# A change to a kernel

A Trainium2 kernel in raw Bass. Each change is traced through the code before it is run; then its result is given, and at the end why.

## The inputs

The reference program's inputs, by name, type and shape:

~~~text
x: float32 [8, 512, 256]
ctx_1024: float32 [8, 512, 256]
mask_BxS2_bf1: bool [8, 512]
L0_attn_W_q: float32 [256, 256]
L0_attn_W_k: float32 [256, 256]
L0_attn_W_v: float32 [256, 256]
L0_attn_W_g: float32 [256, 256]
L0_attn_W_o: float32 [256, 256]
L0_attn_log_decay: float32 [256]
L0_xattn_Wq: float32 [256, 1024]
L0_xattn_bq: float32 [1024]
L0_xattn_Wk: float32 [256, 1024]
L0_xattn_bk: float32 [1024]
L0_xattn_Wv: float32 [256, 1024]
L0_xattn_bv: float32 [1024]
L0_xattn_Wo: float32 [1024, 256]
L0_xattn_bo: float32 [256]
L0_ffn_fast_b: float32 [16, 16]
L0_ffn_w_fc: float32 [1024, 256]
L0_ffn_w_proj: float32 [256, 1024]
L0_ffn_u: float32 [1024, 16]
L0_ffn_v: float32 [16, 256]
L0_ffn_gate: float32 []
~~~

## The kernel

This version passes the check below. Parts that the changes do not touch are left out, as marked.

~~~python
from contextlib import ExitStack
import concourse.bass as bass
from concourse import mybir
ACT = mybir.ActivationFunctionType
ALU = mybir.AluOpType
AX = mybir.AxisListType
F32 = mybir.dt.float32
F32R = mybir.dt.float32r
F16 = mybir.dt.float16
BF16 = mybir.dt.bfloat16
U8 = mybir.dt.uint8
P = 128
B, T, D = 8, 512, 256
DK = D // P
NT = T // P
CHUNK = 32
HEADS, DH = 16, 64
HD = HEADS * DH
PAIRS = HEADS // 2
HALF = PAIRS // 2
HID = 1024
HK = HID // P
# ... lines 23 to 26 left out
SCALE = DH ** -0.5
def split_matmul(pe, out, terms):
    n = len(terms)
    for i, (lh, ll, rh, rl) in enumerate(terms):
        pe.matmul(out, lh, rh, start=(i == 0), stop=False)
        pe.matmul(out, lh, rl, start=False, stop=False)
        mm = pe.matmul(out, ll, rh, start=False, stop=(i == n - 1))
    return mm
def full_matmul(pe, out, terms):
    for i, (l, r) in enumerate(terms):
        mm = pe.matmul(out, l, r, start=(i == 0), stop=(i == len(terms) - 1))
    return mm
def f32(ap):
    return ap.bitcast(F32)
def batch_cols(dram, b):
    v = dram.rearrange("(k p) (b t) -> b p k t", p=P, t=T)
    if isinstance(b, int):
        return v[b]
    return v[bass.ds(b, 1)].rearrange("b p k t -> (b p) k t")
def row_of(dram, b):
    return dram[b:b + 1, :] if isinstance(b, int) else dram[bass.ds(b, 1), :]
def decoder_layer(nc, a, out):
    x1_dram = nc.dram_tensor("x1_scratch", [D, B * T], F32, kind="Internal").ap()
    y2_dram = nc.dram_tensor("y2_scratch", [D, B * T], F32, kind="Internal").ap()
    with ExitStack() as whole:
        def sb(ctx, name, shape, dt):
            return ctx.enter_context(nc.sbuf_tensor(name, shape, dt))
        def sem(name):
            return whole.enter_context(nc.semaphore(name))
# ... lines 56 to 62 stand in the diff
        c["pscale"] = sb(whole, "pscale", [P, DK], F32)
        c["bq"] = sb(whole, "bq", [P, PAIRS], F32)
        c["bk"] = sb(whole, "bk", [P, PAIRS], F32)
        c["bo"] = sb(whole, "bo", [P, DK], F32)
        c["bv"] = sb(whole, "bv", [P, PAIRS], F32)
        ps = whole.enter_context(nc.psum_tensor("ps", [P, 8, T], F32))
        block = whole.enter_context(nc.Block())
        with ExitStack() as ctx:
            f = FeedForward(ctx, sb, sem, c, ps)
        with ExitStack() as attention:
            for w in ("wq", "wk", "wv"):
                c[w + "_hi"] = sb(attention, w + "_hi", [P, DK, HD], F32R)
                c[w + "_lo"] = sb(attention, w + "_lo", [P, DK, HD], F32R)
            c["raw"] = sb(attention, "raw", [P, 2, DK, T], F32)
            c["wo"] = sb(attention, "wo", [P, PAIRS, D], F32)
            with ExitStack() as ctx:
                la = linear_attention_phase(block, ctx, sb, sem, a, c, ps, x1_dram)
            with ExitStack() as ctx:
                ca = cross_attention_phase(block, ctx, sb, sem, a, c, ps, x1_dram, y2_dram, la, f)
        ffn_phase(block, f, ca, c, sem, y2_dram, out)
class Tail:
    pass
class FeedForward:
    RH = 4
    def __init__(self, ctx, sb, named_sem, c, ps):
        def sem(name):
            return named_sem("c_" + name)
# ... lines 90 to 115 left out
        self.HIDDEN = [ps[:, i, :] for i in (5, 6, 1, 2)]
        self.STAT2_FIRST, self.STAT2, self.STAT3 = ps[:, 2, :], ps[:, 0, :], ps[:, 3, :]
        self.OUT = (ps[:, 4, :], ps[:, 7, :])
# ... lines 119 to 122 left out
    def weights_hi(self, act):
        for k in range(DK):
            act.activation(self.w_hi[:, k], self.c["wfc"][:, k], ACT.Copy).then_inc(self.w_round, 1)
# ... lines 126 to 190 left out
def linear_attention_phase(block, ctx, sb, named_sem, a, c, ps, x1_dram):
    def sem(name):
        return named_sem("a_" + name)
    la = Tail()
# ... lines 195 to 198 left out
    sq = sb(ctx, "sq_a", [P, DK, T], F32)
    og = sq
    tile_sum = sb(ctx, "tile_sum_a", [P, T], F32)
    rs = sb(ctx, "rs_a", [P, T], F32)
    x1 = sb(ctx, "x1_a", [P, DK, T], F32)
    x = sb(ctx, "x_in", [P, 2, DK, T], F32)
    og_hi = sb(ctx, "og_hi", [P, DK, T], F32R)
    og_lo = sb(ctx, "og_lo", [P, DK, T], F32R)
    w_hi, w_lo = {}, {}
    w_hi["WoT"] = sb(ctx, "WoT_l0_hi", [P, DK, D], F32R)
    w_lo["WoT"] = sb(ctx, "WoT_l0_lo", [P, DK, D], F32R)
    y = sb(ctx, "y_a", [P, DK, T], F32)
    est, inv = (sb(ctx, n + "_a", [P, T], F32) for n in ("est", "inv"))
    x_hi = sb(ctx, "x_hi", [P, 2, DK, T], F32R)
    x_lo = sb(ctx, "x_lo", [P, 2, DK, T], F32R)
    qm = sb(ctx, "qm", [P, DK, T], F32)
    gate = sb(ctx, "gate", [P, DK, T], F32)
    v = sb(ctx, "v_tok", [P, NT, D], F32)
    s = sb(ctx, "s_masked", [P, NT, P], F32)
    raw = {w: sb(ctx, w + "_l0", [P, DK, D], F32) for w in ("WvT", "Wq", "Wk", "WgT", "WoT")}
    wv = raw["WvT"]
    for w in ("M", "WgT"):
# ... lines 221 to 227 stand in the diff
    factor = sb(ctx, "factor", [P, P], F32)
    dmask = sb(ctx, "dmask", [P, P], F32)
    wpr = sb(ctx, "wpr_raw", [P, HK, D], F32)
    bT = sb(ctx, "bT", [RANK, RANK], F32)
    vr = sb(ctx, "vr", [RANK, D], F32)
    mid = sb(ctx, "mid", [RANK, D], F32)
    gt = sb(ctx, "gt", [P, 1], F32)
    psc = sb(ctx, "psc", [P, D], F32)
    above = sb(ctx, "above", [P, DK, HID], BF16)
    wabs = c["wfc"]
    qk_in, gate_w_in = sem("qk_in"), sem("gate_w_in")
    consts_in, w_in, vec_in, stage_in = sem("consts_in"), sem("w_in"), sem("vec_in"), sem("stage_in")
    setup, decay_in, sig_done = sem("setup"), sem("decay_in"), sem("sig_done")
    pow_step, m_ps, w_split = sem("pow_step"), sem("m_ps"), sem("w_split")
    stage_split, raw_in = sem("stage_split"), sem("raw_in")
    x_in, x_split = [sem("x_in_even"), sem("x_in_odd")], sem("x_split")
    qm_ps, qm_out, g_ps, g_out = sem("qm_ps"), sem("qm_out"), sem("g_ps"), sem("g_out")
    v_ps, v_out, s_ps, s_out = sem("v_ps"), sem("v_out"), sem("s_ps"), sem("s_out")
    o_ps, gate_used, og_split = sem("o_ps"), sem("gate_used"), sem("og_split")
    y_ps, y_out = sem("y_ps"), sem("y_out")
    y_sum_out, sq_sum_out = sem("y_sum_out"), sem("sq_sum_out")
    mean_ps, dev_out, sq_out, var_ps = sem("mean_ps"), sem("dev_out"), sem("sq_out"), sem("var_ps")
    est_out, rs_out, x1_out, stored = sem("est_out"), sem("rs_out"), sem("x1_out"), sem("stored")
    f_in, f_abs, f_sum = sem("f_in"), sem("f_abs"), sem("f_sum")
    f_mid_ps, f_mid = sem("f_mid_ps"), sem("f_mid")
    f_ps, f_scale, f_low_ps, f_low = sem("f_ps"), sem("f_scale"), sem("f_low_ps"), sem("f_low")
    f_above, f_below, f_step = sem("f_above"), sem("f_below"), sem("f_step")
    STAGED, CHUNKS = ("Wq", "Wk", "Wv"), 2 * DK
    QO, G, VY, S, ST = ps[:, 0:2, :], ps[:, 2:4, :], ps[:, 4:6, :], ps[:, 6, :], ps[:, 7, :]
    @block.sync
    def _(sp):
        def load_weight(w, done):
            sp.dma_start(raw[w][:], a["l0_" + w].rearrange("(k p) n -> p k n", p=P)).then_inc(done, 16)
        load_weight("Wq", qk_in)
        load_weight("Wk", qk_in)
        load_weight("WgT", gate_w_in)
        sp.dma_start(x[:, 0], batch_cols(a["xT"], 0)).then_inc(x_in[0], 16)
# ... lines 265 to 271 stand in the diff
        sp.dma_start(wpr[:], a["wprojT"].rearrange("(k p) n -> p k n", p=P)).then_inc(f_in, 16)
        sp.dma_start(bT[:], a["fast_bT"]).then_inc(f_in, 16)
        sp.dma_start(vr[:], a["v"]).then_inc(f_in, 16)
        sp.dma_start(uT[:], a["uT"]).then_inc(f_in, 16)
        sp.dma_start(gt[:], a["gate"].partition_broadcast(P)).then_inc(f_in, 16)
        sp.dma_start(c["wo"][:], a["Wo"].rearrange("(k p) n -> p k n", p=P)).then_inc(vec_in, 16)
        sp.dma_start(c["bq"][:], a["bq"]).then_inc(vec_in, 16)
        sp.dma_start(c["bk"][:], a["bk"]).then_inc(vec_in, 16)
        sp.dma_start(c["bo"][:], a["bo"]).then_inc(vec_in, 16)
        sp.dma_start(c["bv"][:], a["bv"]).then_inc(vec_in, 16)
        def load_and_store(b, par):
            sp.wait_ge(y_out, 2 * b - 2)
            sp.dma_start(x[:, par], batch_cols(a["xT"], b)).then_inc(x_in[par], 16)
            sp.wait_ge(x1_out, b - 1)
            sp.dma_start(batch_cols(x1_dram, b - 2), x1[:]).then_inc(stored, 16)
        with sp.Fori(2, B - 1, 2) as b:
            load_and_store(b, 0)
            load_and_store(b + 1, 1)
        sp.wait_ge(stage_split, 2 * CHUNKS * len(STAGED))
        sp.dma_start(c["raw"][:, 1], batch_cols(a["cT"], 0)).then_inc(raw_in, 16)
        sp.wait_ge(stored, 16)
        sp.dma_start(c["raw"][:, 0], batch_cols(x1_dram, 0)).then_inc(raw_in, 16)
# ... lines 294 to 297 left out
        la.store_last = store_last
    @block.gpsimd
    def _(pool):
# ... lines 301 to 321 left out
        for k in range(DK):
            rows = slice(k * HK // DK, (k + 1) * HK // DK)
            pool.wait_ge(f_above, DK + k + 1)
            pool.wait_ge(f_below, DK + k + 1)
            pool.tensor_tensor(c["tern"][:, rows], c["tern"][:, rows], wpr[:, rows], ALU.subtract).then_inc(f_step, 1)
    @block.scalar
    def _(act):
        act.wait_ge(setup, 3)
        act.wait_ge(decay_in, 16)
        act.activation(decay[:, 0:1], decay[:, 5:6], ACT.Sigmoid).then_inc(sig_done, 1)
        def front(b):
            act.wait_ge(g_ps, b + 1)
            if not (isinstance(b, int) and b == 0):
                act.wait_ge(gate_used, b)
            act.activation(gate[:], G, ACT.Sigmoid).then_inc(g_out, 1)
            for m in range(DK):
# ... lines 338 to 340 left out
                act.activation(qm[:, m], QO[:, m], ACT.Copy).then_inc(qm_out, 1)
# ... lines 342 to 346 left out
        def values(b):
            for n in range(2):
                act.wait_ge(v_ps, 2 * b + n + 1)
                act.activation(v[:, 2 * n:2 * n + 2], VY[:, n].rearrange("p (t n) -> p t n", n=D),
                               ACT.Copy).then_inc(v_out, 1)
# ... lines 352 to 378 left out
        la.square_last = lambda: square(B - 1)
        la.deviation_last = lambda: deviation(B - 1)
    @block.vector
    def _(dve):
        dve.memset(c["mean_w"][:], 1.0 / D).then_inc(setup, 1)
        dve.memset(c["ones_w"][:], 1.0).then_inc(setup, 1)
        dve.memset(c["eps"][:], EPS).then_inc(setup, 1)
        def split_x(b, par):
            dve.wait_ge(x_in[par], 8 * (b - par) + 16)
            if not (isinstance(b, int) and b < 2):
                dve.wait_ge(qm_ps, 2 * b - 2)
            dve.tensor_copy(x_hi[:, par], x[:, par]).then_inc(x_split, 1)
            dve.wait_ge(x_split, 2 * b + 1)
            dve.tensor_tensor(x_lo[:, par], x[:, par], f32(x_hi[:, par]), ALU.subtract).then_inc(x_split, 1)
        def split_weight(i, w, src):
            dve.tensor_copy(w_hi[w][:], src).then_inc(w_split, 1)
            dve.wait_ge(w_split, 2 * i + 1)
            dve.tensor_tensor(w_lo[w][:], src, f32(w_hi[w][:]), ALU.subtract).then_inc(w_split, 1)
        dve.wait_ge(gate_w_in, 16)
        split_weight(0, "WgT", raw["WgT"][:])
        split_x(0, 0)
        dve.wait_ge(m_ps, 1)
# ... lines 401 to 409 stand in the diff
            dve.tensor_scalar(nbit[:], bits[:, j, :], -1.0, 1.0, ALU.mult, ALU.add).then_inc(pow_step, 1)
            n += 1
            dve.wait_ge(pow_step, n)
            dve.scalar_tensor_tensor(out=factor[:], in0=bits[:, j, :], scalar=decay[:, j:j + 1],
                                     in1=nbit[:], op0=ALU.mult, op1=ALU.add).then_inc(pow_step, 1)
            dve.wait_ge(pow_step, n + 1)
            dve.tensor_tensor(dmask[:], dmask[:], factor[:], ALU.mult).then_inc(pow_step, 1)
            n += 2
            if j < 4:
                dve.tensor_tensor(decay[:, j + 1:j + 2], decay[:, j:j + 1], decay[:, j:j + 1],
                                  ALU.mult).then_inc(pow_step, 1)
                n += 1
        dve.wait_ge(pow_step, n)
        def finish_y(b, par):
            for m in range(DK):
                dve.wait_ge(y_ps, 2 * b + m + 1)
                if m == 0 and not (isinstance(b, int) and b == 0):
                    dve.wait_ge(dev_out, b)
                dve.scalar_tensor_tensor(out=y[:, m], in0=x[:, par, m], scalar=2.0, in1=VY[:, m],
                                         op0=ALU.mult, op1=ALU.add).then_inc(y_out, 1)
            dve.wait_ge(y_out, 2 * b + 2)
# ... lines 431 to 444 left out
        def mask_scores(b):
# ... lines 446 to 448 left out
            dve.tensor_tensor(s[:], S.rearrange("p (t n) -> p t n", n=P),
                              dmask[:].rearrange("p (o n) -> p o n", o=1).to_broadcast([P, NT, P]),
# ... lines 451 to 466 left out
        def gated(b):
# ... lines 468 to 473 left out
            dve.tensor_tensor(og[:], QO, gate[:], ALU.mult).then_inc(gate_used, 1)
            dve.wait_ge(gate_used, b + 1)
# ... lines 476 to 495 left out
        def compare_out(k):
            rows = slice(k * HK // DK, (k + 1) * HK // DK)
            bounds = psc[:].rearrange("p (o n) -> p o n", o=1).to_broadcast([P, HK // DK, D])
            dve.scalar_tensor_tensor(out=c["tern"][:, rows], in0=bounds, scalar=0.5, in1=wpr[:, rows],
                                     op0=ALU.mult, op1=ALU.is_lt).then_inc(f_above, 1)
            dve.wait_ge(f_above, DK + k + 1)
            dve.scalar_tensor_tensor(out=wpr[:, rows], in0=bounds, scalar=-0.5, in1=wpr[:, rows],
# ... lines 503 to 532 left out
        la.normalise = normalise
        la.finish_y_last = lambda: finish_y(B - 1, 1)
# ... lines 535 to 537 left out
        la.deviate_last = deviate_last
    @block.tensor
    def _(pe):
        pe.wait_ge(setup, 2)
        pe.wait_ge(qk_in, 32)
        for m in range(DK):
            mm = full_matmul(pe, ps[:, 0, m * D:(m + 1) * D],
                             [(raw["Wq"][:, k, m * P:(m + 1) * P], raw["Wk"][:, k, :]) for k in range(DK)])
        mm.then_inc(m_ps, 1)
# ... lines 547 to 549 left out
        def queries(b, par):
            if not (isinstance(b, int) and b == 0):
                pe.wait_ge(gate_used, b)
# ... lines 553 to 559 left out
        def gates(b, par):
# ... lines 561 to 563 left out
            for m in range(DK):
                mm = project(G[:, m], "WgT", x_hi[:, par], x_lo[:, par], m)
            mm.then_inc(g_ps, 1)
# ... lines 567 to 574 left out
        def values(b, par, tiles):
# ... lines 576 to 578 left out
            for t in tiles:
                mm = full_matmul(pe, vb[:, t], [(x[:, par, k, t * P:(t + 1) * P], wv[:, k, :]) for k in range(DK)])
                if t % 2:
                    mm.then_inc(v_ps, 1)
        def scores(b, par):
# ... lines 584 to 586 left out
            for t in range(NT):
                tok = slice(t * P, (t + 1) * P)
                mm = full_matmul(pe, S[:, tok], [(x[:, par, k, tok], qm[:, k, tok]) for k in range(DK)])
            mm.then_inc(s_ps, 1)
        def attend(b):
            pe.wait_ge(s_out, b + 1)
            pe.wait_ge(v_out, 2 * b + 2)
            for m in range(DK):
                for t in range(NT):
                    mm = pe.matmul(QO[:, m, t * P:(t + 1) * P], v[:, t, m * P:(m + 1) * P], s[:, t],
                                   start=True, stop=True)
                mm.then_inc(o_ps, 1)
# ... lines 599 to 604 left out
        values(0, 0, range(NT))
        attend(0)
        def step(b, par):
# ... lines 608 to 617 left out
            values(b, par, range(1, NT))
# ... lines 619 to 623 left out
        def scale_means():
# ... lines 625 to 630 left out
            for m in range(DK):
                mm = pe.matmul(S[:, D + 2 * m:D + 2 * m + 2], psc[:, m * P:(m + 1) * P], c["ones_w"][:, 0:2],
                               start=True, stop=True)
            mm.then_inc(f_ps, 1)
        def low_rank(k):
            pe.wait_ge(v_out, 2 * k + 6)
            for n in range(2):
                mm = pe.matmul(VY[:, n], mid[:, k * P:(k + 1) * P], uT[:, n * T:(n + 1) * T], start=True, stop=True)
            mm.then_inc(f_low_ps, 1)
# ... lines 640 to 645 left out
                scale_means()
            if b in (2, 3):
                low_rank(b - 2)
        la.outputs_last = lambda: outputs(B - 1)
        la.mean_last = lambda: mean(B - 1)
        la.variance_last = lambda: variance(B - 1)
    la.raw_in, la.vec_in, la.f_step, la.stored, la.stage_split = raw_in, vec_in, f_step, stored, stage_split
    la.qm_ps, la.g_out, la.s_out, la.gate_used, la.y_out, la.rs_out = qm_ps, g_out, s_out, gate_used, y_out, rs_out
    return la
def cross_attention_phase(block, ctx, sb, named_sem, a, c, ps, x1_dram, y2_dram, la, f):
    def sem(name):
        return named_sem("b_" + name)
    ca = Tail()
    raw_x, raw_c = c["raw"][:, 0], c["raw"][:, 1]
    x_hi, x_lo = (sb(ctx, "bx_" + n, [P, DK, T], F32R) for n in ("hi", "lo"))
    c_hi, c_lo = (sb(ctx, "bc_" + n, [P, DK, T], F32R) for n in ("hi", "lo"))
    att_hi, att_lo = (sb(ctx, "att_" + n, [P, HALF, T], F32R) for n in ("hi", "lo"))
    wo_hi, wo_lo = (sb(ctx, "wo_" + n, [P, PAIRS, D], F32R) for n in ("hi", "lo"))
    y2 = sb(ctx, "y2", [P, DK, T], F32)
    pvc = sb(ctx, "pvc", [P, 2, T], F32)
    recip0 = sb(ctx, "recip0", [P, T], F32)
    acc, acc_lo = sb(ctx, "acc", [P, 2, T], F32), sb(ctx, "acc_lo", [P, 2, T], F16)
# ... lines 668 to 682 stand in the diff
    wo_sum, bo = sb(ctx, "wo_sum", [P, PAIRS], F32), sb(ctx, "bo_centred", [P, DK], F32)
    x_in, ctx_in, mask_in, mcol_in, res_in = (sem(n) for n in ("x_in", "ctx_in", "mask_in", "mcol_in", "res_in"))
    consts, mask_done, mcol_out = sem("consts"), sem("mask_done"), sem("mcol_out")
# ... lines 686 to 692 stand in the diff
    wo_split = sem("wo_split")
    wo_centred, bo_ps, bo_centred = sem("wo_centred"), sem("bo_ps"), sem("bo_centred")
    newton, norm_out, att_hi_out, att_out = sem("newton"), sem("norm_out"), sem("att_hi_out"), sem("att_out")
    v_ps, v_out, o_ps, o_out, stored = sem("v_ps"), sem("v_out"), sem("o_ps"), sem("o_out"), sem("stored")
    OWN = (slice(0, DH), slice(DH, P))
# ... lines 698 to 704 stand in the diff
        return b * PAIRS + p
    @block.sync
    def _(sp):
        def load_masks(b):
            sp.dma_start(mask_u8[:], row_of(a["mask"], b).partition_broadcast(P)).then_inc(mask_in, 16)
            cols = a["mask_cols"][b] if isinstance(b, int) else \
                a["mask_cols"][bass.ds(b, 1)].rearrange("b p k -> (b p) k")
            sp.dma_start(mcol_u8[:], cols).then_inc(mcol_in, 16)
        def next_load(b):
            sp.wait_ge(x_split, b)
            sp.dma_start(raw_x, batch_cols(x1_dram, b)).then_inc(x_in, 16)
            sp.wait_ge(c_split, b)
            sp.dma_start(raw_c, batch_cols(a["cT"], b)).then_inc(ctx_in, 16)
            sp.wait_ge(mask_done, b)
            sp.wait_ge(mcol_out, b)
            load_masks(b)
        def store(b):
            sp.wait_ge(o_out, 4 * b + 4)
            sp.dma_start(batch_cols(y2_dram, b), y2[:]).then_inc(stored, 16)
        def load_residual(b):
            if not (isinstance(b, int) and b == 0):
                sp.wait_ge(stored, 16 * b)
# ... lines 727 to 747 left out
    def _(pool):
        def add_key_tiles(g, kt, first):
            total = acc[:]
            pool.wait_ge(exp_out, 4 * g + kt + 1)
            if kt == 1:
# ... lines 753 to 755 left out
            else:
                pool.wait_ge(acc_out, 3 * g + kt - 1)
                pool.tensor_tensor(total, total, prob[:, kt], ALU.add).then_inc(acc_out, 1)
# ... lines 759 to 771 left out
            pool.tensor_tensor(x_lo[:], raw_x, f32(x_hi[:]), ALU.subtract).then_inc(x_split, 1)
        def split_c(b):
            pool.wait_ge(c_rounded, b + 1)
            pool.tensor_tensor(c_lo[:], raw_c, f32(c_hi[:]), ALU.subtract).then_inc(c_split, 1)
        def split_output_weight():
            pool.wait_ge(wo_centred, 2)
            pool.wait_ge(la.y_out, 2 * B)
            pool.tensor_copy(wo_hi[:], wo[:]).then_inc(wo_split, 1)
            pool.wait_ge(wo_split, 1)
            pool.tensor_tensor(wo_lo[:], wo[:], f32(wo_hi[:]), ALU.subtract).then_inc(wo_split, 1)
        def batch(b, first, last):
            for p in range(PAIRS):
                g = per_pair(b, p)
                add_key_tiles(g, 1, first and p == 0)
                if p == PAIRS - 2 and not last:
                    split_x(b + 1)
                add_key_tiles(g, 2, False)
                add_key_tiles(g, 3, False)
                high_sums(g, first and p == 0)
                low_sums(g)
                if p == PAIRS - 3 and not last:
                    split_c(b + 1)
# ... lines 794 to 800 stand in the diff
        pool.tensor_copy(c_hi[:], raw_c).then_inc(c_rounded, 1)
# ... lines 802 to 807 stand in the diff
            batch(b, False, False)
        batch(B - 1, False, True)
    @block.scalar
    def _(act):
        def exps(b, g, i, first):
            act.wait_ge(st_ps, 4 * g + i + 1)
            if i == 0:
                act.wait_ge(mcol_out, b + 1)
            if not first:
                if i == 0:
                    act.wait_ge(pv_ps, g)
                act.wait_ge(acc_out, 3 * g - 3 + max(i, 1))
            act.activation(prob[:, i].rearrange("p h t -> p (h t)"), SCORE[i % 2].rearrange("p h t -> p (h t)"),
                           ACT.Exp, scale=SCALE, bias=mcol[:, i:i + 1]).then_inc(exp_out, 1)
        def values_copied(g, par, first):
            act.wait_ge(pv_ps, g + 1)
            if not first:
                act.wait_ge(norm_out, g - 1)
            act.activation(pvc[:, par], PV, ACT.Copy).then_inc(pvc_out, 1)
        def reciprocal_estimate(g, first):
            act.wait_ge(den_ps, g + 1)
            if not first:
                act.wait_ge(newton, 2 * g)
            act.activation(recip0[:], DEN, ACT.Ln).then_inc(log_out, 1)
            act.wait_ge(log_out, g + 1)
            act.activation(recip0[:], recip0[:], ACT.Exp, scale=-1.0).then_inc(recip0_out, 1)
        def attended_hi(b, g, p, first):
            act.wait_ge(norm_out, g + 1)
            if p == HALF:
                act.wait_ge(o_ps, 2 * DK * b + DK)
# ... lines 838 to 846 stand in the diff
        def queries_hi(g, p, bank=QUERY):
            act.wait_ge(q_ps, g + 1)
            act.activation(q_hi[:, p % 2], bank, ACT.Identity, bias=c["bq"][:, p:p + 1]).then_inc(q_hi_out, 1)
        def values_out(b, tiles):
            for i in tiles:
                kt, n = divmod(i, 2)
                act.wait_ge(v_ps, 8 * b + i + 1)
                act.activation(v[:, kt, n * T:(n + 1) * T], VAL[i % 2], ACT.Copy).then_inc(v_out, 1)
        def round_x(b):
            act.wait_ge(x_in, 16 * b)
            act.wait_ge(q_ps, PAIRS * b)
            act.activation(x_hi[:], raw_x, ACT.Copy).then_inc(x_rounded, 1)
        def round_c(b):
            act.wait_ge(ctx_in, 16 * b)
            act.wait_ge(k_ps, PAIRS * b)
            act.activation(c_hi[:], raw_c, ACT.Copy).then_inc(c_rounded, 1)
        def batch(b, first, last):
            for p in range(PAIRS):
                g = per_pair(b, p)
                head = first and p == 0
                nxt = not (last and p == PAIRS - 1)
                nxt2 = not (last and p >= PAIRS - 2)
# ... lines 869 to 874 stand in the diff
                    f.norm2_square(act, 0, 0)
                if last and p == PAIRS - 2:
                    f.weights_hi(act)
# ... lines 878 to 885 stand in the diff
                    attended_hi(b, g - 1, p - 1, first)
                elif not first:
                    attended_hi(b - 1, g - 1, PAIRS - 1, False)
                if last and p == PAIRS - 2:
                    f.norm2_root(act, 0, True)
                if nxt2:
                    keys_hi(g + 2, p2)
                    if p == PAIRS - 3 and not last:
                        round_c(b + 1)
                    queries_hi(g + 2, p2)
                if p == PAIRS - 1 and not last:
                    act.wait_ge(pv_ps, PAIRS * (b + 1))
                    values_out(b + 1, range(2 * NT))
        act.wait_ge(la.vec_in, 16 * 5)
        act.wait_ge(la.f_step, 3 * DK + DK)
        for g in range(2):
            keys_hi(g, g, FIRST_KEY[g])
        for g in range(2):
            queries_hi(g, g, FIRST_QUERY[g])
        values_out(0, (0, 1, 2))
        la.square_last()
# ... lines 907 to 913 stand in the diff
        batch(B - 1, False, True)
        def last_reciprocal():
            reciprocal_estimate(PAIRS * B - 1, False)
        def last_attended():
            attended_hi(B - 1, PAIRS * B - 1, PAIRS - 1, False)
        ca.last_reciprocal_estimate, ca.last_attended_hi = last_reciprocal, last_attended
    @block.vector
    def _(dve):
        tiles_scored = dve.alloc_register("tiles_scored")
        def prepare_mask(b, first):
            dve.wait_ge(mask_in, 16 * b + 16)
            if not first:
                dve.wait_ge(nm_out, 8 * PAIRS * b)
            dve.tensor_scalar(mask[:], mask_u8[:], 1.0, -MASKED, ALU.subtract, ALU.mult).then_inc(mask_done, 1)
        def prepare_mask_columns(b, first):
            dve.wait_ge(mcol_in, 16 * b + 16)
            if not first:
                dve.wait_ge(exp_out, 4 * PAIRS * b)
            dve.tensor_scalar(mcol[:], mcol_u8[:], 1.0, -MASKED, ALU.subtract, ALU.mult).then_inc(mcol_out, 1)
        def negated_maxima(b, g, p):
            if p == 0:
                dve.wait_ge(mask_done, b + 1)
            for t in range(NT):
                if isinstance(b, int):
                    dve.wait_ge(smax_ps, NT * g + t + 1)
                else:
                    dve.wait_ge(smax_ps, tiles_scored)
# ... lines 941 to 947 stand in the diff
            dve.wait_ge(newton, 2 * g + 1)
            dve.scalar_tensor_tensor(out=DEN, in0=DEN, scalar=2.0, in1=recip0[:], op0=ALU.subtract,
                                     op1=ALU.mult).then_inc(newton, 1)
        def normalise(g, p):
            dve.wait_ge(newton, 2 * g + 2)
            dve.wait_ge(pvc_out, g + 1)
            dve.scalar_tensor_tensor(out=DEN, in0=pvc[:, p % 2], scalar=-1.0, in1=DEN, op0=ALU.mult,
                                     op1=ALU.mult).then_inc(norm_out, 1)
        def attended_lo(g, p):
            dve.wait_ge(att_hi_out, g + 1)
            dve.scalar_tensor_tensor(out=att_lo[:, p % HALF], in0=DEN, scalar=c["bv"][:, p:p + 1],
                                     in1=f32(att_hi[:, p % HALF]), op0=ALU.add, op1=ALU.subtract).then_inc(att_out, 1)
        def keys_lo(g, p, bank=KEY):
            dve.wait_ge(k_hi_out, g + 1)
            dve.scalar_tensor_tensor(out=k_lo[:, p % 2], in0=bank, scalar=c["bk"][:, p:p + 1],
                                     in1=f32(k_hi[:, p % 2]), op0=ALU.add, op1=ALU.subtract).then_inc(k_lo_out, 1)
        def queries_lo(g, p, bank=QUERY):
            dve.wait_ge(q_hi_out, g + 1)
            dve.scalar_tensor_tensor(out=q_lo[:, p % 2], in0=bank, scalar=c["bq"][:, p:p + 1],
                                     in1=f32(q_hi[:, p % 2]), op0=ALU.add, op1=ALU.subtract).then_inc(q_lo_out, 1)
        def projected_out(b, half, first):
# ... lines 969 to 979 left out
        def batch(b, first, last):
            for p in range(PAIRS):
                g = per_pair(b, p)
                nxt = not (last and p == PAIRS - 1)
# ... lines 984 to 986 left out
                if nxt:
# ... lines 988 to 1026 left out
        dve.tensor_tensor(bo[:], c["bo"][:], ps[:, 1, 0:1].to_broadcast([P, DK]), ALU.subtract).then_inc(bo_centred, 1)
        dve.wait_ge(bo_centred, 1)
        dve.wait_ge(consts, 3)
        negated_maxima(0, 0, 0)
        batch(0, True, False)
        dve.reg_mov(tiles_scored, NT * (per_pair(1, 0) + 1) + 1)
# ... lines 1033 to 1035 left out
        def last_reciprocal():
            reciprocal(PAIRS * B - 1)
            normalise(PAIRS * B - 1, PAIRS - 1)
        ca.last_reciprocal = last_reciprocal
        ca.last_attended_lo = lambda: attended_lo(PAIRS * B - 1, PAIRS - 1)
        ca.last_projected = lambda: projected_out(B - 1, 1, False)
    @block.tensor
    def _(pe):
        def heads(bank, w, r_hi, r_lo, p):
            cols = slice(p * P, (p + 1) * P)
            return split_matmul(pe, bank, [(c[w + "_hi"][:, k, cols], c[w + "_lo"][:, k, cols],
                                            r_hi[:, k], r_lo[:, k]) for k in range(DK)])
        def keys(b, g, p, bank=KEY):
            if p == 0:
                pe.wait_ge(c_split, b + 1)
            heads(bank, "wk", c_hi, c_lo, p).then_inc(k_ps, 1)
        def queries(b, g, p, bank=QUERY):
            if p == 0:
                pe.wait_ge(x_split, b + 1)
            heads(bank, "wq", x_hi, x_lo, p).then_inc(q_ps, 1)
        def key_scores(g, p, kt):
            par, cols, banks = p % 2, slice(kt * P, (kt + 1) * P), SCORE[kt % 2]
# ... lines 1058 to 1080 stand in the diff
                    pe.wait_ge(exp_out, 4 * g + 3)
                for h in range(2):
                    cols = slice((2 * p + h) * DH, (2 * p + h + 1) * DH)
                    mm = pe.matmul(PV[OWN[h], :], v[:, kt, cols], prob[:, kt, h, :],
                                   start=(kt == 0), stop=(kt == NT - 1))
            if tiles[-1] == NT - 1:
                mm.then_inc(pv_ps, 1)
        def sums(g):
            for n, part in enumerate((acc_hi, acc_lo)):
                pe.wait_ge((sum_hi_out, sum_lo_out)[n], (2 * g + 2, g + 1)[n])
                for h in range(2):
                    mm = pe.matmul(DEN[OWN[h], :], ones_h[:], part[:, h, :], start=(n == 0), stop=(n == 1))
            mm.then_inc(den_ps, 1)
        def values(b, tiles):
            for i in tiles:
                kt, n = divmod(i, 2)
                if i >= 2:
                    pe.wait_ge(v_out, 8 * b + i - 1)
                split_matmul(pe, VAL[i % 2], [
                    (c_hi[:, k, kt * P:(kt + 1) * P], c_lo[:, k, kt * P:(kt + 1) * P],
                     c["wv_hi"][:, k, n * T:(n + 1) * T], c["wv_lo"][:, k, n * T:(n + 1) * T])
                    for k in range(DK)]).then_inc(v_ps, 1)
        def project(b, half, first):
# ... lines 1104 to 1106 left out
            for m in range(DK):
                cols = slice(m * P, (m + 1) * P)
                for i in range(HALF):
# ... lines 1110 to 1114 left out
                    mm = pe.matmul(OUT[m], wo_hi[:, p, cols], att_lo[:, i], start=False, stop=(i == HALF - 1))
                mm.then_inc(o_ps, 1)
        def batch(b, first, last):
            for p in range(PAIRS):
                g = per_pair(b, p)
                head = first and p == 0
                nxt = not (last and p == PAIRS - 1)
# ... lines 1122 to 1126 left out
                if nxt:
# ... lines 1128 to 1140 left out
                key_scores(g, p, 1)
                if nxt:
                    pe.wait_ge(q_lo_out, g + 2)
                    if p == 1 and not first:
                        pe.wait_ge(o_out, 2 * DK * b)
                    if p == HALF + 1:
                        pe.wait_ge(o_out, 2 * DK * b + DK)
                    max_scores(g + 1, pn, 1)
                pe.wait_ge(exp_out, 4 * g + 1)
                key_scores(g, p, 2)
                if nxt:
                    pe.wait_ge(nm_out, 8 * g + 10)
                    max_scores(g + 1, pn, 2)
                pe.wait_ge(exp_out, 4 * g + 2)
                key_scores(g, p, 3)
                if nxt:
                    pe.wait_ge(nm_out, 8 * g + 12)
                    max_scores(g + 1, pn, 3)
                weighted_values(g, p, (0, 1))
                pe.wait_ge(exp_out, 4 * g + 4)
                if not head:
                    sums(g - 1)
                weighted_values(g, p, (2, 3))
# ... lines 1164 to 1170 stand in the diff
                    queries(b2, g + 2, p2)
                if p == 0 and not first:
                    project(b - 1, 1, False)
                if p == HALF:
                    project(b, 0, first)
                if p == PAIRS - 1 and not last:
                    values(b + 1, range(2 * NT))
        pe.wait_ge(la.stage_split, 2 * 2 * DK * 3)
        pe.wait_ge(la.g_out, B)
        for g in range(2):
            keys(0, g, g, FIRST_KEY[g])
        la.outputs_last()
        pe.wait_ge(la.s_out, B)
        for g in range(2):
            queries(0, g, g, FIRST_QUERY[g])
        pe.wait_ge(la.vec_in, 16 * 5)
        for m in range(DK):
            mm = pe.matmul(ps[:, 1, 0:1], c["mean_w"][:], c["bo"][:, m:m + 1], start=(m == 0), stop=(m == DK - 1))
        mm.then_inc(bo_ps, 1)
        pe.wait_ge(la.y_out, 2 * B)
        values(0, (0, 1))
        la.mean_last()
        values(0, (2, 3, 4))
        la.variance_last()
        values(0, (5, 6, 7))
        pe.wait_ge(v_out, 8)
        pe.wait_ge(q_lo_out, 2)
        pe.wait_ge(k_lo_out, 2)
        for t in range(NT):
            if t == 1:
                pe.wait_ge(la.rs_out, 2 * B - 1)
            if t > 1:
                pe.wait_ge(nm_out, 2 * t - 2)
# ... lines 1204 to 1210 stand in the diff
        batch(B - 1, False, True)
        def last_sums():
            pe.wait_ge(att_out, PAIRS * B - 1)
            sums(PAIRS * B - 1)
        ca.last_sums = last_sums
        ca.last_project = lambda: project(B - 1, 1, False)
    ca.acc_out, ca.pvc_out, ca.o_out, ca.stored, ca.exp_out = acc_out, pvc_out, o_out, stored, exp_out
    return ca
def ffn_phase(block, f, ca, c, named_sem, y2_dram, out):
    def sem(name):
        return named_sem("c_" + name)
    mean3_ps, dev3_out, sq3_out, var3_ps = sem("mean3_ps"), sem("dev3_out"), sem("sq3_out"), sem("var3_ps")
    est3_out, rs3_out, x3_out = sem("est3_out"), sem("rs3_out"), sem("x3_out")
    y3_sum_out, sq3_sum_out = sem("y3_sum_out"), sem("sq3_sum_out")
    pscale, RH, HIDDEN, OUT, STAT2, STAT3 = c["pscale"], f.RH, f.HIDDEN, f.OUT, f.STAT2, f.STAT3
    r, rr, h_hi, h_lo = f.r, f.rr, f.h_hi, f.h_lo
    y3, dev3, sq3, x3, y3_sum, sq3_sum = f.y3, f.dev3, f.sq3, f.x3, f.y3_sum, f.sq3_sum
    @block.sync
    def _(sp):
        def load(b):
            sp.wait_ge(f.x2_out, b - 1)
            sp.wait_ge(ca.stored, 16 * b + 16)
# ... lines 1233 to 1371 left out
    def _(pe):
# ... lines 1373 to 1392 left out
        def project(b, m, tiles):
            for k in tiles:
# ... lines 1395 to 1397 left out
                mm = pe.matmul(OUT[m], w, h_lo[:, k, :], start=False, stop=(k == HK - 1))
            if tiles[-1] == HK - 1:
                mm.then_inc(f.p_ps, 1)
# ... lines 1401 to 1438 left out
        var3(B - 1)
def kernel(**inputs):
    import numpy as np
    import concourse.bacc as bacc
    from concourse.bass_utils import run_bass_kernel_spmd
    i = {k: np.asarray(v) for k, v in inputs.items()}
    def columns(v):
        return v.reshape(-1, P).T
    key, query = np.arange(P)[:, None], np.arange(P)[None, :]
    diff = query - key
    seen = (diff >= 0) & (key // CHUNK == query // CHUNK)
    bits = np.stack([((diff >> j) & 1) * seen for j in range(5)] + [seen], 1).astype(np.float32)
    arrays = {
        "xT": i["x"].reshape(B * T, D).T, "cT": i["ctx_1024"].reshape(B * T, D).T,
        "mask": i["mask_BxS2_bf1"].view(np.uint8),
        "mask_cols": i["mask_BxS2_bf1"].view(np.uint8).reshape(B, NT, P).transpose(0, 2, 1),
        "l0_Wq": i["L0_attn_W_q"], "l0_Wk": i["L0_attn_W_k"], "l0_WvT": i["L0_attn_W_v"].T,
        "l0_WgT": i["L0_attn_W_g"].T, "l0_WoT": i["L0_attn_W_o"].T,
        "log_decay": i["L0_attn_log_decay"].reshape(1, D),
        "Wq": i["L0_xattn_Wq"], "Wk": i["L0_xattn_Wk"], "Wv": i["L0_xattn_Wv"], "Wo": i["L0_xattn_Wo"],
        "bq": columns(i["L0_xattn_bq"]), "bk": columns(i["L0_xattn_bk"]), "bo": columns(i["L0_xattn_bo"]),
# ... lines 1460 to 1466 stand in the diff
    for name, v in arrays.items():
        v = np.ascontiguousarray(v)
        sent[f"in_{name}"] = v
        aps[name] = nc.dram_tensor(f"in_{name}", v.shape, mybir.dt.from_np(v.dtype), kind="ExternalInput").ap()
    out = nc.dram_tensor("outT", (D, B * T), F32, kind="ExternalOutput").ap()
    decoder_layer(nc, aps, out)
    got = run_bass_kernel_spmd(nc, [sent], core_ids=[0]).results[0]["outT"]
    return got.T.reshape(B, T, D)
~~~

## The check

Each version is built for the chip and then run in the instruction-level simulator with its race detector on. The run must end, and the outputs must be finite and agree with the reference within bounds. A version can fail by a data race, a semaphore race, a deadlock, NaN or inf, wrong values, a read of memory that it has not written, or a refusal by the build. The simulator fills memory that was never written with NaN and refuses most reads of bytes that still belong to an earlier tile.

## Change 1, to the kernel above

~~~diff
--- before.py
+++ after.py
@@ -56,7 +56,6 @@
         c = {}
         c["mean_w"] = sb(whole, "mean_w", [P, P], F32)
         c["ones_w"] = sb(whole, "ones_w", [P, P], F32)
-        c["ident"] = sb(whole, "ident", [P, P], F32R)
         c["eps"] = sb(whole, "eps", [P, 1], F32)
         c["wfc"] = sb(whole, "wfc", [P, DK, HID], F32)
         c["tern"] = sb(whole, "tern", [P, HK, D], BF16)
@@ -221,7 +220,6 @@
         w_hi[w] = sb(ctx, w + "_l0_hi", [P, DK, D], F32R)
         w_lo[w] = sb(ctx, w + "_l0_lo", [P, DK, D], F32R)
     stage = c["raw"][:].rearrange("p k i t -> p k (i t)")
-    ident_f = sb(ctx, "ident_f", [P, P], F32)
     bits = sb(ctx, "bits", [P, 6, P], F32)
     nbit = sb(ctx, "nbit", [P, P], F32)
     decay = sb(ctx, "decay", [P, 6], F32)
@@ -265,7 +263,6 @@
         sp.dma_start(decay[:, 5:6], a["log_decay"][:, 0:1].partition_broadcast(P)).then_inc(decay_in, 16)
         load_weight("WoT", w_in)
         load_weight("WvT", w_in)
-        sp.dma_start(ident_f[:], a["ident"]).then_inc(consts_in, 16)
         sp.dma_start(bits[:], a["bits"]).then_inc(consts_in, 16)
         sp.dma_start(x[:, 1], batch_cols(a["xT"], 1)).then_inc(x_in[1], 16)
         sp.dma_start(wfc[:], a["wfcT"].rearrange("(k p) n -> p k n", p=P)).then_inc(f_in, 16)
@@ -401,9 +398,8 @@
         split_weight(1, "M", ps[:, 0, :].rearrange("p (k n) -> p k n", k=DK))
         dve.wait_ge(w_in, 32)
         split_weight(2, "WoT", raw["WoT"][:])
-        dve.wait_ge(consts_in, 32)
+        dve.wait_ge(consts_in, 16)
         dve.wait_ge(sig_done, 1)
-        dve.tensor_copy(c["ident"][:], ident_f[:]).then_inc(setup, 1)
         dve.tensor_copy(dmask[:], bits[:, 5, :]).then_inc(pow_step, 1)
         n = 1
         for j in range(5):
@@ -668,15 +664,16 @@
     acc_hi = sb(ctx, "acc_hi", [P, 2, T], F16)
     prob = sb(ctx, "prob", [P, NT, 2, T], F32)
     junk = sb(ctx, "junk", [P, 2, 2, T], BF16)
-    shift = sb(ctx, "shift", [P, T], F32R)
-    sb(ctx, "spare", [P, DK, T], F32)
+    shift = sb(ctx, "shift", [P, 2, T], F32R)
+    sb(ctx, "spare", [P, T + 2 * P], F32)
     v = sb(ctx, "v_b", [P, NT, HD], F32)
     q_hi, q_lo, k_hi, k_lo = (sb(ctx, n, [P, 2, T], F32R) for n in ("q_hi", "q_lo", "k_hi", "k_lo"))
     mask_u8 = sb(ctx, "mask_u8", [P, T], U8)
     mask = sb(ctx, "mask", [P, T], F32)
     mcol_u8 = sb(ctx, "mcol_u8", [P, NT], U8)
     mcol = sb(ctx, "mcol", [P, NT], F32)
-    nmx = sb(ctx, "nmx", [P, NT, P], F32R)
+    sb(ctx, "spare_end", [P, NT, P - 4], F32)
+    nmx = sb(ctx, "nmx", [P, 2, 2, NT], F32R)
     ones_r = sb(ctx, "ones_r", [P, P], F32R)
     ones_h = sb(ctx, "ones_h", [P, DH], F16)
     wo = c["wo"]
@@ -686,7 +683,7 @@
     x_rounded, x_split, c_rounded, c_split = sem("x_rounded"), sem("x_split"), sem("c_rounded"), sem("c_split")
     q_ps, q_hi_out, q_lo_out = sem("q_ps"), sem("q_hi_out"), sem("q_lo_out")
     k_ps, k_hi_out, k_lo_out = sem("k_ps"), sem("k_hi_out"), sem("k_lo_out")
-    smax_ps, nm_out, row_ps, row_out = sem("smax_ps"), sem("nm_out"), sem("row_ps"), sem("row_out")
+    smax_ps, nm_out, row_in = sem("smax_ps"), sem("nm_out"), [sem("row_in_even"), sem("row_in_odd")]
     st_ps, exp_out, pv_ps, pvc_out, acc_out = sem("st_ps"), sem("exp_out"), sem("pv_ps"), sem("pvc_out"), sem("acc_out")
     sum_hi_out, sum_lo_out = sem("sum_hi_out"), sem("sum_lo_out")
     den_ps, log_out, recip0_out = sem("den_ps"), sem("log_out"), sem("recip0_out")
@@ -698,7 +695,7 @@
     SCORE = (ps[:, 0:2, :], ps[:, 2:4, :])
     SMAX = (ps[:, 4:6, :], ps[:, 6:8, :])
     FIRST_KEY, FIRST_QUERY = (ps[:, 2, :], ps[:, 3, :]), (ps[:, 6, :], ps[:, 0, :])
-    PV, ROW, KEY, QUERY, DEN = ps[:, 0, :], ps[:, 1, :], ps[:, 2, :], ps[:, 6, :], ps[:, 3, :]
+    PV, KEY, QUERY, DEN = ps[:, 0, :], ps[:, 2, :], ps[:, 6, :], ps[:, 3, :]
     VAL = (ps[:, 4, :], ps[:, 5, :])
     OUT = (ps[:, 4, :], ps[:, 7, :])
     def per_pair(b, p):
@@ -794,7 +791,6 @@
                 if last and p == PAIRS - 2:
                     pool.wait_ge(q_ps, PAIRS * B)
                     f.ternary(pool)
-        pool.memset(f32(nmx[:]), 0.0).then_inc(consts, 1)
         pool.memset(f32(ones_r[:]), 1.0).then_inc(consts, 1)
         pool.memset(ones_h[:], 1.0).then_inc(consts, 1)
         pool.wait_ge(la.raw_in, 32)
@@ -802,6 +798,8 @@
         split_c(0)
         pool.tensor_copy(x_hi[:], raw_x).then_inc(x_rounded, 1)
         split_x(0)
+        pool.wait_ge(la.gate_used, B)
+        pool.memset(f32(shift[:]), 0.0).then_inc(consts, 1)
         split_output_weight()
         batch(0, True, False)
         with pool.Fori(1, B - 1) as b:
@@ -838,9 +836,11 @@
             if p == 0 and not first:
                 act.wait_ge(o_ps, 2 * DK * b)
             act.activation(att_hi[:, p % HALF], DEN, ACT.Identity, bias=c["bv"][:, p:p + 1]).then_inc(att_hi_out, 1)
-        def shift_row(g):
-            act.wait_ge(row_ps, g + 1)
-            act.activation(shift[:], ROW, ACT.Copy).then_inc(row_out, 1)
+        def maxima_to_rows(g, p):
+            act.wait_ge(nm_out, 8 * g + 8)
+            for h in range(2):
+                act.dma_start(f32(shift[h * DH:h * DH + 1, p % 2]),
+                              f32(nmx[:, p % 2, h])).then_inc(row_in[p % 2], 16)
         def keys_hi(g, p, bank=KEY):
             act.wait_ge(k_ps, g + 1)
             act.activation(k_hi[:, p % 2], bank, ACT.Identity, bias=c["bk"][:, p:p + 1]).then_inc(k_hi_out, 1)
@@ -869,6 +869,8 @@
                 p2 = (p + 2) % PAIRS
                 for i in range(NT):
                     exps(b, g, i, head)
+                if nxt:
+                    maxima_to_rows(g + 1, (p + 1) % PAIRS)
                 if p == PAIRS - 2 and not last:
                     round_x(b + 1)
                 if last and p == HALF - 2:
@@ -878,8 +880,6 @@
                 if not head:
                     reciprocal_estimate(g - 1, first and p == 1)
                 values_copied(g, p % 2, first and p < 2)
-                if nxt:
-                    shift_row(g + 1)
                 if first and p == 1:
                     act.wait_ge(la.stored, 16 * B)
                 if p > 0:
@@ -907,7 +907,8 @@
         values_out(0, (3, 4, 5))
         la.deviation_last()
         values_out(0, (6, 7))
-        shift_row(0)
+        act.wait_ge(consts, 3)
+        maxima_to_rows(0, 0)
         batch(0, True, False)
         with act.Fori(1, B - 1) as b:
             batch(b, False, False)
@@ -941,7 +942,7 @@
                     dve.reg_add(tiles_scored, tiles_scored, 1)
                 for h in range(2):
                     dve.tensor_tensor_reduce(junk[:, t % 2, h], SMAX[t % 2][:, h], mask[:], -1.0, -LOWEST, ALU.add,
-                                             ALU.min, nmx[:, t, h * DH:h * DH + 1]).then_inc(nm_out, 1)
+                                             ALU.min, nmx[:, p % 2, h, t:t + 1]).then_inc(nm_out, 1)
         def reciprocal(g):
             dve.wait_ge(recip0_out, g + 1)
             dve.tensor_tensor(DEN, DEN, recip0[:], ALU.mult).then_inc(newton, 1)
@@ -1058,23 +1059,20 @@
             if kt == 0:
                 pe.wait_ge(k_lo_out, g + 1)
                 pe.wait_ge(q_lo_out, g + 1)
-                pe.wait_ge(row_out, g + 1)
             for n, (l, r) in enumerate(((k_hi, q_hi), (k_lo, q_hi), (k_hi, q_lo))):
                 for h in range(2):
                     pe.matmul(banks[:, h], l[OWN[h], par, cols], r[OWN[h], par], start=(n == 0), stop=False)
+            if kt == 0:
+                pe.wait_ge(row_in[par], 16 * (g - par) + 32)
             for h in range(2):
-                mm = pe.matmul(banks[:, h], ones_r[OWN[h], :], shift[OWN[h], :], start=False, stop=True)
+                rows = shift[OWN[h], par].rearrange("d (q t) -> d t q", t=NT)
+                mm = pe.matmul(banks[:, h], ones_r[OWN[h], :], rows, start=False, stop=True)
             mm.then_inc(st_ps, 1)
         def max_scores(g, p, t):
             par, toks = p % 2, slice(t * P, (t + 1) * P)
             for h in range(2):
                 mm = pe.matmul(SMAX[t % 2][:, h], q_hi[OWN[h], par, toks], k_hi[OWN[h], par], start=True, stop=True)
             mm.then_inc(smax_ps, 1)
-        def maxima_to_row(g):
-            pe.wait_ge(nm_out, 8 * g + 8)
-            for t in range(NT):
-                mm = pe.matmul(ROW[:, t * P:(t + 1) * P], nmx[:, t, :], c["ident"][:], start=True, stop=True)
-            mm.then_inc(row_ps, 1)
         def weighted_values(g, p, tiles):
             for kt in tiles:
                 if kt == 0:
@@ -1164,7 +1162,7 @@
                 if last and p == PAIRS - 2:
                     f.var2_first(pe)
                 if nxt:
-                    maxima_to_row(g + 1)
+                    pe.wait_ge(nm_out, 8 * g + 16)
                 if nxt2:
                     b2 = b if p < PAIRS - 2 else b + 1
                     keys(b2, g + 2, p2)
@@ -1204,7 +1202,6 @@
             max_scores(0, 0, t)
         pe.wait_ge(consts, 3)
         pe.wait_ge(bo_centred, 1)
-        maxima_to_row(0)
         batch(0, True, False)
         with pe.Fori(1, B - 1) as b:
             batch(b, False, False)
@@ -1460,7 +1457,7 @@
         "bv": columns(i["L0_xattn_bv"]),
         "fast_bT": i["L0_ffn_fast_b"].T, "wfcT": i["L0_ffn_w_fc"].T, "wprojT": i["L0_ffn_w_proj"].T,
         "uT": i["L0_ffn_u"].T, "v": i["L0_ffn_v"], "gate": i["L0_ffn_gate"].reshape(1, 1),
-        "ident": np.eye(P, dtype=np.float32), "bits": bits,
+        "bits": bits,
     }
     nc = bacc.Bacc("TRN2", target_bir_lowering=False, num_devices=1)
     sent, aps = {}, {}
~~~

### Trace

1. Hunks in order.
- `ident`, `ident_f`, the ident DMA and the dve copy are removed, and `consts_in` is now waited at 16.
- `shift` becomes [P,2,T]. `spare` becomes T+2P words, `spare_end` is new, and `nmx` becomes [P,2,2,NT].
- Semaphores `row_ps` and `row_out` give way to `row_in` (even, odd). ROW (bank 1) is dropped.
- The pool's memset of `nmx` becomes a memset of `shift` after `gate_used >= B`.
- ACT: `shift_row` becomes `maxima_to_rows`, two DMAs, now issued right after the exps.
- DVE writes `nmx[:, p % 2, h, t:t+1]`.
- PE: the `row_out` wait goes, a `row_in` wait stands before the `ones_r` matmuls, which read `shift` with step NT. `maxima_to_row` goes, and a bare `nm_out` wait remains in the loop.

2. Is the layout right? Source `nmx[:, par, h]` is 128 partitions by 4, so its element order is q*4+t. The destination is one row of 512, so column q*4+t holds the value of token t*128+q. `"d (q t) -> d t q"` reads t outer and q inner, giving output column t*128+q. That is the query order of `r[OWN[h], par]`. Rows 1..63 and 65..127 of `shift` must be zero, since `ones_r` sums 64 rows; the memset gives that, and only rows 0 and 64 are rewritten. Values agree.

3. `row_in` counts. Even g=0 waits 32, from two DMAs of 16. g=2 waits 16*2+32=64. g=1 waits 32, and g=63 (par 1) waits 16*62+32=1024=32*32. Can DMAs of g+2 fill the count for g? They are issued in ACT's step g+1, after exps(g+1) saw `st_ps` 4(g+1)+4, which follows PE's wait for g. Closed by `act.wait_ge(st_ps, 4 * g + i + 1)`. The Trainium skill's DMA page warns about two in-flight DMAs sharing a semaphore; here only the full sum of both is waited for.

4. Overwrites. `shift[par]` is rewritten for g+2 after all `st_ps` of g+1, so key_scores(g) has finished. `nmx[par]` is rewritten by negated_maxima(g+3) after max_scores(g+3), which PE issues in step g+2, after it waited `row_in` for g+1. Both close.

5. First trip. `consts` reaches 3 from ones_r, ones_h and shift. ACT waits `consts` 3 before `maxima_to_rows(0, 0)`, so the DMA follows the memset. The pool reaches the memset after split_x(0) and `gate_used` 8, both fed by earlier phase work; dve's `consts` wait comes after la's last gating. No cycle.

6. Aliasing of `shift` with the first phase. Cross offsets: through junk 88064 bytes, `shift` 88064..92160. In la, leaving out the unseen lines 195 to 198, the weight splits end at 90112 and `bits` runs to 93184. On that count `shift` would cover `WgT` lo and `bits`, though the unseen lines move what it really covers: gates(B-1) precedes `g_out`, the gating multiply and `gate_used` B; `bits` is only read in setup. Closed by `pool.wait_ge(la.gate_used, B)`. Tiles after `spare` move by 1024 relative to their base; v_b and q/k are written after `la.f_step`. The FeedForward layout is left out, so its overlap with the second half of `shift` cannot be checked.

7. Space. Whole: 512+512+32+8192+4096+32+32+32+32+32=13504. Attention: 49152+8192+8192=65536. Cross: 128000 through q/k, plus 512+2048+32+32+1984+64+512+128+32+32=133376. The sum is 212416, below about 212,800 by about 400 bytes. It fits, narrowly.

8. Does ACT's earlier wait deadlock? ACT now waits `nm_out` 8(g+1)+8 before reciprocal_estimate(g-1). Could dve want reciprocal(g-1) before negated_maxima(g+1)? PE's sums(g-1) stands after max_scores(g+1,3), which waits `nm_out` 8g+12, so dve already had to run negated_maxima(g+1) first. attended_hi(g-1) follows the same sums. No cycle.

9. Waits lost on PE at the start: maxima_to_row(0) waited `nm_out` 8, protecting banks 4 to 7. Now key_scores(0,0,0) waits `row_in`, whose DMAs wait `nm_out` 8; max_scores(1,1,1) is after it. The order of max_scores(1,1,0) is in lines left out. In the loop `pe.wait_ge(nm_out, 8 * g + 16)` keeps the old value, protecting bank 6 for QUERY.

10. Waits lost with `row_out`. shift_row(g) used to follow values_copied(g-1) on ACT, so `row_out` g+1 also showed that PV, bank 0, had been copied. key_scores(g,p,0) writes bank 0. The new `row_in` wait comes after the six split matmuls, and its DMAs are issued before values_copied(g-1). `k_lo_out` and `q_lo_out` >= g+1 come from dve's step g-2, so they do not cover it either. A `pvc_out` wait in lines 1122 to 1126, left out, could. Those five lines must hold `nxt2`, `pn`, `p2`, probably key_scores(g,p,0), and have room for one more. The question stays open.

11. New operands. Both DMA sides are bitcast to F32, so there is no cast, and ACT may issue DMAs. Shapes differ ([1,512] against [128,4]) with equal counts. The moving operand with a 16-byte step is slower; the Trainium skill states no prohibition. `nmx` is still rounded by the F32R output. `setup` loses its fourth increment; visible waits ask for at most 3.

12. Weighing: data order, counts, overwrites, deadlock and space close. The riskiest access is the bank-0 write by key_scores(g,p,0) against ACT's PV copy. No printed line closes or convicts it, since the loop head is left out; a race there would be the first failure. Next comes the unseen FeedForward overlap. The printed lines show no certain fault, so a pass is forecast with moderate confidence.

Verdict before the run: it passes the check (chance of passing: 62 in 100).

### Result

The version passed the check. It also gave the right result on a Trainium2 chip.

## Why change 1 passed

A near version failed with a data race:

~~~text
PsumBankConflict: PSUM bank conflict (core 0): PE WRITE(ps) and the earlier DVE READ(ps) both use PSUM bank 6, partitions 0-31, and nothing orders them: the earlier instruction is DVE instruction #195 and engine PE is only synchronized with DVE instructions through #190.
[cut]
~~~

From that version to this one:

~~~diff
--- before.py
+++ after.py
@@ -1162,4 +1162,6 @@
                 if last and p == PAIRS - 2:
                     f.var2_first(pe)
+                if nxt:
+                    pe.wait_ge(nm_out, 8 * g + 16)
                 if nxt2:
                     b2 = b if p < PAIRS - 2 else b + 1
~~~

The riskiest place is the removal of `maxima_to_row`. Besides its matmuls it carried `pe.wait_ge(nm_out, 8 * g + 8)`, called with `g + 1`, so 8g+16. The new `row_in` wait stands elsewhere and does not replace it there. The change keeps the value as a bare `pe.wait_ge(nm_out, 8 * g + 16)`.

Without it, PE's last printed wait on the maxima is `8 * g + 12`, which covers tiles 0 and 1 only, since each tile adds 2. `max_scores(g + 1, pn, 3)` fills `SMAX[1]`, banks 6 and 7, and DVE reads them in `tensor_tensor_reduce`. Then `queries(b2, g + 2, p2)` writes `QUERY`, bank 6.

The near version lacks just the two added lines. Its message names a PE write and DVE read #195 in bank 6, with PE synchronized only through #190. The pair is likely the query projection against the tile 3, head 0 reduction. The rule comes from the message and from the Trainium skill's PSUM page: two engines must not be in one bank and quadrant unordered.

The row transfers hold because `row_in[par]` is waited at `16 * (g - par) + 32`, the full sum of both DMAs of every pair of that parity so far.

The trace in hindsight. The forecast was right. Step 9 decided it: it noted that the kept `8 * g + 16` wait protects bank 6 for `QUERY`, which the near version's message confirms. Step 12 instead ranked the bank 0 write against the PV copy as riskiest. Step 10 left that open because the head of PE's loop is left out, and its remark on what those lines hold was a guess. The result settles that doubt for the checker: bank 0 is ordered, by lines not printed. It also settles step 6's unseen FeedForward overlap, and step 7's space sum, which recounts to 212416 bytes against about 212,800. The loop-head order in step 9 rested on left-out lines as well.

To carry over. When a block of matmuls is removed from PE's stream and its result now travels by DMA, list the waits inside the block and check, for the next write to each PSUM bank, that the last reader's full count is still waited for before it.
